# A change to a kernel

A Trainium2 kernel in raw Bass. Each change is traced through the code before it is run; then its result is given, and at the end why.

## The inputs

From the reference program:

~~~python
kernel_name = 'mk_prb_d4_jaxref_r8_578ae8'
~~~

The reference program's inputs, by name, type and shape:

~~~text
L0_attn_x: float32 [8, 512, 128]
L0_attn_Wq: float32 [128, 128]
L0_attn_bq: float32 [128]
L0_attn_Wk: float32 [128, 128]
L0_attn_bk: float32 [128]
L0_attn_Wv: float32 [128, 128]
L0_attn_bv: float32 [128]
L0_attn_temperature: float32 [16, 1, 1]
L0_ffn_w_gate: int32 [384, 128]
L0_ffn_w_up: int32 [384, 128]
L0_ffn_w_down: int32 [128, 384]
L1_attn_Wq: float32 [128, 128]
L1_attn_bq: float32 [128]
L1_attn_Wk: float32 [128, 128]
L1_attn_bk: float32 [128]
L1_attn_Wv: float32 [128, 128]
L1_attn_bv: float32 [128]
L1_attn_Wo: float32 [128, 128]
L1_attn_bo: float32 [128]
L1_ffn_r1_w: float32 [64, 134]
L1_ffn_r1_b: float32 [64]
L1_ffn_r2_w: float32 [32, 64]
L1_ffn_w_up: float32 [32, 512, 128]
L1_ffn_w_down: float32 [32, 128, 256]
L1_ffn_a_up: float32 [16, 256, 128]
L1_ffn_a_down: float32 [16, 128, 128]
L2_attn_Wq: float32 [128, 128]
L2_attn_Wk: float32 [128, 128]
L2_attn_Wv: float32 [128, 128]
L2_attn_Wm1: float32 [32, 128]
L2_attn_bm1: float32 [32]
L2_attn_Wm2: float32 [16, 32]
L2_attn_bm2: float32 [16]
L2_attn_Wproj: float32 [128, 128]
L2_attn_Wfc: float32 [512, 128]
L2_attn_Wcp: float32 [128, 512]
L2_ffn_w_g: float32 [8, 128]
L2_ffn_c_fc: float32 [8, 128, 512]
L2_ffn_c_proj: float32 [8, 512, 128]
L3_attn_Wq: float32 [128, 128]
L3_attn_Wk: float32 [128, 128]
L3_attn_Wv: float32 [128, 128]
L3_attn_Wb: float32 [128, 4]
L3_attn_conv_q_w: float32 [128, 4]
L3_attn_conv_k_w: float32 [128, 4]
L3_attn_conv_v_w: float32 [128, 4]
L3_attn_ms_w3: float32 [128, 3]
L3_attn_ms_w15: float32 [128, 15]
L3_attn_ms_w31: float32 [128, 31]
L3_attn_kernel_mix_w: float32 [96, 32]
L3_attn_channel_mixer_w: float32 [128, 128]
L3_attn_fusion_w1: float32 [140, 256]
L3_attn_fusion_b1: float32 [256]
L3_attn_fusion_w2: float32 [256, 12]
L3_attn_fusion_b2: float32 [12]
L3_attn_o_norm_w: float32 [32]
L3_attn_Wo: float32 [128, 128]
L3_ffn_v_first: float32 [4, 256, 128]
L3_ffn_capital_shares: float32 [3]
L3_ffn_ln1_w: float32 [128]
L3_ffn_ln1_b: float32 [128]
L3_ffn_ln2_w: float32 [128]
L3_ffn_ln2_b: float32 [128]
L3_ffn_Wr: float32 [128, 128]
L3_ffn_Wv: float32 [128, 128]
L3_ffn_Wo: float32 [128, 128]
L3_ffn_Ws: float32 [128, 128]
L3_ffn_K_rwkv: float32 [2, 128, 512]
L3_ffn_V_rwkv: float32 [2, 512, 128]
L3_ffn_conf_rwkv: float32 [2, 128]
L3_ffn_W1: float32 [128, 128]
L3_ffn_W2: float32 [128, 128]
L3_ffn_W3: float32 [128, 128]
L3_ffn_conf_trans: float32 [128]
L3_ffn_w_diff: float32 [128]
L3_ffn_W_aff: float32 [128, 3]
L3_ffn_W_bridge: float32 [128, 128]
~~~

## The kernel

This version passes the check below. Parts that the changes do not touch are left out, as marked.

~~~python
import itertools
from contextlib import ExitStack
import numpy as np
import concourse.bass as bass
from concourse import mybir
F32 = mybir.dt.float32
I32 = mybir.dt.int32
U32 = mybir.dt.uint32
BF16 = mybir.dt.bfloat16
ALU = mybir.AluOpType
ACT = mybir.ActivationFunctionType
AX = mybir.AxisListType
NB, T, C = 8, 512, 128
# ... lines 14 to 18 left out
class Core:
    def __init__(self, nc, ctx):
        self.nc, self.ctx, self.sems = nc, ctx, []
    def sb(self, name, shape, dt=F32):
        return self.ctx.enter_context(self.nc.sbuf_tensor(name, shape, dt))
    def ps(self, name, shape, dt=F32):
        return self.ctx.enter_context(self.nc.psum_tensor(name, shape, dt))
    def sem(self, name):
        self.sems.append(self.nc.alloc_semaphore(name))
        return self.sems[-1]
# ... lines 29 to 37 left out
def layer_norm(nc, g, tag, src, dst, dst_T, scale=1.0, bias=None, by_row=False, ahead=None):
    ctx = ExitStack()
    with ctx:
# ... lines 41 to 43 left out
        ps = k.ps(f"ln{tag}_ps", [128, 3, T])
        var_ready, std_ready, rstd_ready, xn_ready, last_ready, turned, copied = (g.sem(f"ln{tag}_{n}") for n in (
# ... lines 46 to 50 left out
        with nc.Block() as block:
# ... lines 52 to 72 left out
            def _(a):
                a.wait_ge(var_ready, 1)
                a.activation(std[:], var[:], ACT.Sqrt).then_inc(std_ready, 1)
                for b in range(NB):
                    a.wait_ge(turned, b + 1)
# ... lines 78 to 81 left out
            def _(pe):
                for b in range(NB):
# ... lines 84 to 90 left out
                    m.then_inc(turned, 1)
# ... lines 92 to 110 left out
def spill_left(sp, rows, parts, sem):
    for part, t, n in LEFT_COPIES:
        sp.dma_start(rows[:, t:t + n], parts[:, part].unsqueeze(1).broadcast_to([128, n, T])).then_inc(sem, 16)
# ... lines 114 to 120 left out
def attention0(nc, g, w):
    ctx = ExitStack()
    with ctx:
# ... lines 124 to 134 left out
        with c1:
            k1 = Core(nc, c1)
# ... lines 137 to 146 left out
            with nc.Block() as block:
# ... lines 148 to 173 left out
                def _(v):
# ... lines 175 to 184 left out
                    def second(b):
# ... lines 186 to 189 left out
                        v.tensor_tensor(rest[:, s], KV[:, s], parts[:, b % NR, 0], ALU.subtract).then_inc(S["second_rest"], 1)
                    def third(b):
                        s = b % 2
                        v.wait_ge(S["second_cast"], b + 1)
                        v.tensor_tensor(rest[:, s], rest[:, s], parts[:, b % NR, 1], ALU.subtract).then_inc(S["third_rest"], 1)
# ... lines 195 to 204 left out
                def _(a):
                    def first(b):
# ... lines 207 to 209 left out
                        a.copy(parts[:, b % NR, 0], KV[:, b % 2]).then_inc(S["first_cast"], 1)
                    a.wait_ge(g.a0_loaded, 7 * 16)
                    first(0)
                    for b in range(NB):
# ... lines 214 to 218 left out
                        a.copy(parts[:, b % NR, 1], rest[:, s]).then_inc(S["second_cast"], 1)
# ... lines 220 to 232 left out
        ps_s = [k.ps(f"a0_scores{i}", [128, 2, T]) for i in range(3)]
        ps_o = [k.ps(f"a0_out{i}", [128, T]) for i in range(2)]
        S = {n: g.sem(f"a0_{n}") for n in (
            "zeroed", "scores_ready", "max_ready", "exp_ready", "scale_ready", "used", "added")}
# ... lines 237 to 247 left out
        with nc.Block() as block:
# ... lines 249 to 255 left out
            def _(v):
# ... lines 257 to 272 left out
                def add_out(b, s):
                    v.wait_ge(S["used"], b * NRD + NRD)
                    xr = g.X[:, b].rearrange("p r c -> p (r c)")
                    v.tensor_tensor(xr, xr, ps_o[s][:], ALU.add).then_inc(S["added"], 1)
# ... lines 277 to 342 left out
def ffn0(nc, g, w):
    NH = 3
    ctx = ExitStack()
    with ctx:
# ... lines 347 to 353 left out
        ps_o = [k.ps(f"f0_o{i}", [128, T]) for i in range(2)]
        S = {n: g.sem(f"f0_{n}") for n in ("weights", "gu", "sig", "h", "out", "added")}
        with nc.Block() as block:
            @block.vector
            def _(v):
# ... lines 359 to 365 left out
                def add(b):
                    v.wait_ge(S["out"], b + 1)
                    xb = g.X[:, b].rearrange("p r c -> p (r c)")
                    v.tensor_tensor(xb, xb, ps_o[b % 2][:], ALU.add).then_inc(S["added"], 1)
# ... lines 370 to 416 left out
def project1(nc, g, weights, weights_loaded, rows_q, rows_k, v_rows, scatter):
    c1 = ExitStack()
    with c1:
        k1 = Core(nc, c1)
# ... lines 421 to 425 left out
        ps_r = [k1.ps(f"a1_proj{i}", [128, 2, T]) for i in range(2)]
        ps_v = [k1.ps(f"a1_proj_v{i}", [128, T]) for i in range(2)]
        S = {n: g.sem(f"a1p_{n}") for n in ("projected", "rot_read", "v_done", "v_read",
                                            "parts_ready")}
# ... lines 430 to 487 left out
def attention_rows1(nc, k, w, rows_q, rows_k, v_rows):
    KR = HD * TERMS
    A = {"bo": k.sb("a1_bo", [128, C]), "Wo": k.sb("a1_Wo", [128, 2, C]), "pickZ": k.sb("a1_pickZ", [128, 16]),
         "Qh": k.sb("a1_Qh", [128, 2, 8, T], BF16), "Kh": k.sb("a1_Kh", [128, 2, 8, T], BF16),
         "Vb": k.sb("a1_V", [128, 2, R, C]),
         "loaded": nc.alloc_semaphore("a1_loaded"), "ones": nc.alloc_semaphore("a1_ones"),
         "v_loaded": [nc.alloc_semaphore(f"a1_v_loaded{s}") for s in range(2)],
         "rows": [[nc.alloc_semaphore(f"a1_rows{s}{hf}") for hf in range(2)] for s in range(2)]}
# ... lines 496 to 503 left out
    def ahead(sp):
        load(sp, 0, 0, 0)
        load(sp, 0, 0, 1)
        for x in range(2):
            for n in range(3):
                p = 64 * x + KR + n
                sp.dma_start(A["Kh"][p:p + 1].rearrange("o s p t -> o (s p) t"), w["ones_row"]).then_inc(A["ones"], 16)
        load_v(sp, 0, 0)
        sp.dma_start(A["bo"][:], w["L1_attn_bo"].unsqueeze(0).broadcast_to([128, C])).then_inc(A["loaded"], 16)
        sp.dma_start(A["Wo"][:], w["L1_Wo"]).then_inc(A["loaded"], 16)
        sp.dma_start(A["pickZ"][:], w["L1_pickZ"]).then_inc(A["loaded"], 16)
        load(sp, 1, 1, 0)
    A["load"], A["load_v"], A["ahead"] = load, load_v, ahead
    return A
def attend1(nc, g, A, gather):
# ... lines 519 to 525 left out
    with ctx:
# ... lines 527 to 540 left out
        ps_s = [k.ps(f"a1_scores{i}", [128, T]) for i in range(2)]
        ps_o = k.ps("a1_out", [128, T])
        ps_p = k.ps("a1_proj", [128, T])
        S = {n: g.sem(f"a1_{n}") for n in (
            "v_ready", "first_scores", "max_ready", "max_turned", "max_copied",
            "max_split", "max_spilled", "max_moved", "scores_ready", "exp_ready", "used", "oz_copied", "z_turned",
            "rz_ready", "rz_wide", "spread", "out_ready", "y_ready", "y_read", "bo_added")}
# ... lines 548 to 559 left out
        with nc.Block() as block:
# ... lines 561 to 706 left out
            def _(a):
                def copy_max(m, first=False):
# ... lines 709 to 711 left out
                    a.copy(maxT[:], ps_p[0:NM, 0:128]).then_inc(S["max_copied"], 1)
                def copy_out(m, hf):
                    a.wait_ge(S["used"], (m + 1) * NRD)
                    a.copy(OZ[:, hf], ps_o[:]).then_inc(S["oz_copied"], 1)
# ... lines 716 to 871 left out
def turn_rows(nc, g, tag, src, dst, E):
    ctx = ExitStack()
    with ctx:
        k = Core(nc, ctx)
        ps = [k.ps(f"{tag}_turned{i}", [E, T]) for i in range(3)]
        turned, read_a, read_v = (g.sem(f"{tag}_{n}") for n in ("turned", "read_a", "read_v"))
        def spread(b):
            return (dst[:, b].rearrange("e (p r) -> e r p", r=R), ps[b % 3][:].rearrange("e (r p) -> e r p", r=R))
        with nc.Block() as block:
            @block.tensor
            def _(pe):
                for b in range(NB):
# ... lines 884 to 887 left out
                    m.then_inc(turned, 1)
            @block.scalar
            def _(a):
                for b in range(0, NB, 2):
                    a.wait_ge(turned, b + 1)
                    out, in_ = spread(b)
                    a.copy(out, in_).then_inc(read_a, 1)
            @block.vector
            def _(v):
                for b in range(1, NB, 2):
                    v.wait_ge(turned, b + 1)
                    out, in_ = spread(b)
                    v.tensor_copy(out, in_).then_inc(read_v, 1)
def route1(nc, g, w, tops, idx_put, idx_get, ahead):
# ... lines 902 to 905 left out
    with ctx:
        k = Core(nc, ctx)
        NT = NB * R
# ... lines 909 to 917 left out
        with c1:
            k1 = Core(nc, c1)
# ... lines 920 to 929 left out
            S = {n: g.sem(f"f1_{n}") for n in ("loaded", "abs_ready", "sums", "roots", "stats_ready", "turned", "stT_ready",
# ... lines 931 to 933 left out
            with nc.Block() as block:
# ... lines 935 to 969 left out
                def _(a):
                    def features(b):
                        a.wait_ge(S["turned"], b + 1)
                        if b >= 2:
                            a.wait_ge(S["h_done"], b - 1)
                        a.copy(stT[:, b % 2], ps_t[b % 2][:]).then_inc(S["stT_ready"], 1)
# ... lines 976 to 994 left out
                def _(pe):
                    def turn(b):
# ... lines 997 to 1002 left out
                        m.then_inc(S["turned"], 1)
# ... lines 1004 to 1029 left out
        with c2:
# ... lines 1031 to 1034 left out
            with nc.Block() as block:
                @block.vector
                def _(v):
                    v.tensor_reduce(q[:], P[:], AX.X, ALU.max)
                    v.drain()
                    v.tensor_tensor(P[:], P[:], bc(q[:], SH), ALU.subtract).then_inc(sub, 1)
# ... lines 1041 to 1066 left out
        with c3:
            k3 = Core(nc, c3)
            NQ = 4
            LQ = NTOK // NQ
            ST = k3.sb("f1_ST", [NE, NB, T])
            turn_rows(nc, g, "f1_score", P[:].rearrange("p (b r) e -> p b r e", r=R), ST, NE)
            SQ, eqm, pre, D = (k3.sb(f"f1_{n}", [128, LQ]) for n in ("SQ", "eqm", "pre", "D"))
# ... lines 1074 to 1078 left out
            ps_c = k3.ps("f1_ps_c", [128, 4])
# ... lines 1080 to 1082 left out
            with nc.Block() as block:
# ... lines 1084 to 1091 left out
                def _(v):
# ... lines 1093 to 1130 left out
                    v.scalar_tensor_tensor(D[:], pre[:], off[:], D[:], ALU.add, ALU.mult).then_inc(S["D_ready"], 1)
# ... lines 1132 to 1144 left out
                def _(pe):
                    pe.wait_ge(S["spread"], 7 * 16)
                    with pe.Fori(0, 30) as i:
                        pe.wait_ge(S["count_ready"], i + 1)
                        pe.matmul(ps_c[:, 0:1], fold[:], cnt[:], start=True, stop=True).then_inc(S["folded"], 1)
# ... lines 1150 to 1160 left out
def experts1(nc, g, w, ahead):
# ... lines 1162 to 1165 left out
    with ctx:
# ... lines 1167 to 1180 left out
        S = {n: g.sem(f"f1e_{n}") for n in ("x_turned", "xT_ready", "gu_done", "sg_ready", "h_ready", "y_done", "y_ready")}
        loaded = [g.sem(f"f1e_loaded{i}") for i in range(NL)]
        adapter = [g.sem(f"f1e_adapter{i}") for i in range(NL // 2)]
        stored = [g.sem(f"f1e_stored{i}") for i in range(NL)]
        with nc.Block() as block:
# ... lines 1186 to 1244 left out
            def _(v):
                def turned(e):
# ... lines 1247 to 1267 left out
            def _(a):
                def out(e):
# ... lines 1270 to 1272 left out
                    a.copy(ye[:, e % NL].rearrange("p h c -> p (h c)"), ps_y[0:HALF, e % 2, 0:2 * C]).then_inc(S["y_ready"], 1)
# ... lines 1274 to 1290 left out
def layer1(nc, g, w):
    ctx = ExitStack()
    with ctx:
# ... lines 1294 to 1300 left out
        weights_loaded = nc.alloc_semaphore("a1_weights_loaded")
# ... lines 1302 to 1324 left out
def route2(nc, g, w, tops, idx_put, idx_get, mix):
    NE, CAP = 8, int(1.25 * NTOK * 2 / 8)
    NT = NB * R
    KE = 2 * NE
    ctx = ExitStack()
    with ctx:
# ... lines 1331 to 1338 left out
        with c1:
            k1 = Core(nc, c1)
            eq, rest = k1.sb("f2_eq", [128, NT, NE]), k1.sb("f2_rest", [128, NT, NE])
            ps_l = [k1.ps(f"f2_ps_l{i}", [128, NT // 2, NE]) for i in range(2)]
            S = {n: g.sem(f"f2_{n}") for n in ("loaded", "mix_loaded", "logits", "gap_ready", "exp_ready")}
            with nc.Block() as block:
# ... lines 1345 to 1351 left out
                def _(v):
# ... lines 1353 to 1358 left out
                    v.tensor_tensor(q[:], tops[1][:], tops[0][:], ALU.subtract).then_inc(S["gap_ready"], 1)
# ... lines 1360 to 1382 left out
        with c3:
# ... lines 1384 to 1393 left out
            ps_c = k3.ps("f2_ps_c", [KE, 1])
            S = {n: g.sem(f"f2p_{n}") for n in ("loaded", "total_ready", "off_ready", "D_ready", "D_turned",
                                                "hid_done", "hid_ready", "made", "taken")}
            flat = HT[:].rearrange("e b t -> e (b t)")
            with nc.Block() as block:
# ... lines 1399 to 1445 left out
                def _(pe):
# ... lines 1447 to 1470 left out
                    pe.matmul(ps_c[:], after[:], total[:], start=True, stop=True).then_inc(S["off_ready"], 1)
# ... lines 1472 to 1499 left out
        S = {n: g.sem(f"f2e_{n}") for n in ("x_turned", "xT_ready", "h_done", "r_ready", "h_ready",
                                            "y_done", "y_ready", "free")}
# ... lines 1502 to 1603 left out
def scan2(nc, g, mix, yT, scatter):
    ORDER = (0, 2, 4, 6, 1, 3, 5, 7)
    NT = len(ORDER)
    ctx = ExitStack()
    with ctx:
# ... lines 1609 to 1611 left out
        state = k.sb("a2_state", [128, NT, T])
# ... lines 1613 to 1617 left out
        S = {n: g.sem(f"a2_{n}") for n in ("gated", "expanded", "k_read", "kv_done", "scanned", "state_ready", "picked",
                                           "y_read")}
        with nc.Block() as block:
            @block.tensor
            def _(pe):
                def expand(b, n):
# ... lines 1624 to 1628 left out
                    if i >= 2:
                        pe.wait_ge(S["kv_done"], i - 1)
                        pe.wait_ge(S["scanned"], i - 1)
                        pe.wait_ge(S["state_ready"], i - 1)
# ... lines 1633 to 1637 left out
                def add_up(b, half):
                    pe.wait_ge(S["state_ready"], b * NT + half * 4 + 4)
# ... lines 1640 to 1655 left out
            def _(a):
                def copy(i):
                    a.wait_ge(S["expanded"], i + 1)
                    if i >= 2:
                        a.wait_ge(S["kv_done"], i - 1)
                    a.copy(gk_e[:, i % 2], ps_k[:]).then_inc(S["k_read"], 1)
# ... lines 1662 to 1672 left out
            def _(v):
# ... lines 1674 to 1678 left out
                def run(b, n):
# ... lines 1680 to 1685 left out
                    v.tensor_tensor(state[:, n], state[:, n], ps_q[i % 2][:], ALU.mult).then_inc(S["state_ready"], 1)
# ... lines 1687 to 1699 left out
def finish2(nc, g, weights, weights_loaded, yT, gather):
# ... lines 1701 to 1704 left out
    with ctx:
# ... lines 1706 to 1716 left out
        S = {n: g.sem(f"a2m_{n}") for n in ("y_done", "p_done", "p_read", "sq_ready", "y_added", "f_done",
                                            "f_read", "h_ready", "m_done", "m_added")}
        got = [g.sem(f"f2_got{b}") for b in range(NB)]
        with nc.Block() as block:
# ... lines 1721 to 1770 left out
            def _(a):
                def taken(b):
# ... lines 1773 to 1775 left out
                    a.copy(ypT[:, b % 2], ps_p[:]).then_inc(S["p_read"], 1)
# ... lines 1777 to 1826 left out
def layer2(nc, g, w):
    ctx = ExitStack()
    with ctx:
# ... lines 1830 to 1855 left out
        weights_loaded = nc.alloc_semaphore("a2_weights_loaded")
# ... lines 1857 to 1862 left out
def ffn3(nc, g, w):
    NT = NB * R
    NF = 4
    ctx = ExitStack()
    with ctx:
# ... lines 1868 to 1873 left out
        weights_loaded = nc.alloc_semaphore("f3_weights_loaded")
        mix_loaded = nc.alloc_semaphore("f3_mix_loaded")
        c1 = ExitStack()
        with c1:
            k1 = Core(nc, c1)
            rows = k1.sb("f3_rows", [128, NB, R, C])
            km = Core(nc, ExitStack())
            W = km.sb("f3_W", [C, 5, C])
# ... lines 1882 to 1886 left out
            layer_norm(nc, g, "3a", g.XN, rows, HT, scale=ln_cols[:, 0:1], bias=ln_cols[:, 1:2], by_row=True,
                       ahead=load_weights)
            Ws2 = km.sb("f3_Ws2", [C, C])
            rg, pr = km.sb("f3_rg", [C, 2, T]), km.sb("f3_pr", [C, 2, T])
            ps_r, ps_v, ps_s, ps_o = ([km.ps(f"f3_ps_{n}{i}", [128, T]) for i in range(2)] for n in "rvso")
            S = {n: g.sem(f"f3_{n}") for n in ("w_done", "w_ready", "r_done", "v_done", "s_done", "r_ready",
                                               "sg_ready", "p_ready", "o_done", "o_read")}
            with nc.Block() as block:
                @block.tensor
                def _(pe):
                    def inputs(b):
# ... lines 1898 to 1901 left out
                        pe.matmul(ps_r[i][:], W[:, 0], x, start=True, stop=True).then_inc(S["r_done"], 1)
                        pe.matmul(ps_v[i][:], W[:, 1], x, start=True, stop=True).then_inc(S["v_done"], 1)
                        pe.matmul(ps_s[i][:], Ws2[:], x, start=True, stop=True).then_inc(S["s_done"], 1)
                    def outputs(b):
                        pe.wait_ge(S["p_ready"], b + 1)
                        if b >= 2:
                            pe.wait_ge(S["o_read"], b - 1)
# ... lines 1909 to 1913 left out
                    pe.matmul(ps_o[0][:, 0:C], W[:, 3], W[:, 4], start=True, stop=True).then_inc(S["w_done"], 1)
# ... lines 1915 to 1921 left out
                def _(a):
                    for b in range(NB):
# ... lines 1924 to 1927 left out
                        a.activation(rg[:, i], ps_r[i][:], ACT.Sigmoid).then_inc(S["r_ready"], 1)
                        a.wait_ge(S["s_done"], b + 1)
                        a.activation(SG[:, b], ps_s[i][:], ACT.Sigmoid).then_inc(S["sg_ready"], 1)
                @block.vector
                def _(v):
# ... lines 1933 to 1939 left out
                    def add(b):
                        v.wait_ge(S["o_done"], b + 1)
                        v.tensor_tensor(g.XN[:, b], g.XN[:, b], ps_o[b % 2][:].rearrange("p (r c) -> p r c", r=R), ALU.add
                                        ).then_inc(S["o_read"], 1)
# ... lines 1944 to 1946 left out
                    v.wait_ge(S["w_done"], 1)
                    v.tensor_copy(Ws2[:], ps_o[0][:, 0:C]).then_inc(S["w_ready"], 1)
# ... lines 1949 to 1956 left out
def experts3(nc, g, weights, weights_loaded, SG, HT):
# ... lines 1958 to 1960 left out
    with ctx:
# ... lines 1962 to 1973 left out
        S = {n: g.sem(f"f3e_{n}") for n in ("bids_done", "conf_ready", "bids_read", "h_done", "g_ready", "relu_ready", "h_ready",
                                            "y_done", "yT_ready", "turned", "added")}
        with nc.Block() as block:
            @block.tensor
            def _(pe):
# ... lines 1979 to 2012 left out
                def turn(b, e):
# ... lines 2014 to 2020 left out
                    m.then_inc(S["turned"], 1)
# ... lines 2022 to 2039 left out
            def _(a):
# ... lines 2041 to 2050 left out
                def evict(b, e):
                    j = 3 * b + e
                    a.wait_ge(S["y_done"], j + 1)
                    if j >= 2:
                        a.wait_ge(S["turned"], j - 1)
                    a.copy(yT[:, j % 2], ps_y[j % 2][:]).then_inc(S["yT_ready"], 1)
# ... lines 2057 to 2067 left out
            def _(v):
# ... lines 2069 to 2076 left out
                def winners(b):
# ... lines 2078 to 2095 left out
                    v.tensor_tensor(w_, w_, top[:].unsqueeze(2).broadcast_to([128, R, 3]), ALU.is_equal)
# ... lines 2097 to 2100 left out
                def add(b, e):
                    j = 3 * b + e
                    v.wait_ge(S["turned"], j + 1)
# ... lines 2104 to 2121 left out
def attention3(nc, g, w):
    k = Core(nc, ExitStack())
    NC3 = T // 32
    with k.ctx:
        VT = k.sb("a3_VT", [C, NB, PAD3 + T])
        MS = k.sb("a3_MS", [C, NB, T])
        spill = {n: nc.dram_tensor(f"a3_spill_{n}", (NB, 128, m * T), F32, kind="Internal").ap()
                 for n, m in (("q", 1), ("ka", 2), ("vk", 2))}
        taps = k.sb("a3_taps", [C, 3 + 15 + 31])
        MK2 = k.sb("a3_MK2", [C, C])
# ... lines 2132 to 2137 stand in the diff
            kw = Core(nc, ExitStack())
            consts = [kw.sb("a3_W", [C, 4, C]), kw.sb("a3_cwr", [128, 3, 4, C]), kw.sb("a3_MKT", [C, 3, C]),
                      kw.sb("a3_CM", [C, C]), taps, kw.sb("a3_hm8", [128, 2, 8]), kw.sb("a3_sp8", [8, 2, 128]),
                      kw.sb("a3_low", [128, 32]), kw.sb("a3_incl", [128, 32])]
            consts_loaded = nc.alloc_semaphore("a3_consts_loaded")
            def load_consts(sp):
                for t, src in zip(consts, (w["L3_Wqkvb"], w["L3_cwr"].unsqueeze(0).broadcast_to([128, 3, 4, C]), w["L3_MKT"],
                                           w["L3_attn_channel_mixer_w"], w["L3_taps"], w["L3_hm8"], w["L3_sp8"],
                                           w["L3_low"], w["L3_incl32"])):
                    sp.dma_start(t[:], src).then_inc(consts_loaded, 16)
# ... lines 2148 to 2157 stand in the diff
EARLY3 = 5
def tap_sum(v, VT, taps, D, b, s):
    x, tap = VT[:, b, PAD3 - s:PAD3 - s + T], taps[:, 18 + MS3 - 1 - s:18 + MS3 - s]
# ... lines 2161 to 2166 stand in the diff
    with ctx:
        k = Core(nc, ctx)
        W, cwr, MKT, CM, taps, hm8, sp8, low, incl = consts
        We = k.sb("a3_We", [C, 3, 4, C])
        MK = k.sb("a3_MK", [C, 3, C])
        small = k.sb("a3_small", [8, 1])
        sg, y, sq = k.sb("a3_sg", [C, 3, T]), k.sb("a3_y", [C, 2, 2, T]), k.sb("a3_sq", [C, 2, T])
        beta, kb, vb = (k.sb(f"a3_{n}", [C, T]) for n in ("beta", "kb", "vb"))
        nrm, rs = k.sb("a3_nrm", [8, T]), k.sb("a3_rs", [8, T])
        ka, vk = k.sb("a3_ka", [C, 2, 2, T]), k.sb("a3_vk", [C, 2, 2, T])
# ... lines 2177 to 2181 left out
        S = {n: g.sem(f"a3a_{n}") for n in (
            "mk_done", "mk_read", "we_ready", "proj_done", "beta_done", "beta_ready", "sig_ready", "y_ready", "sq_ready",
            "sums_done", "roots_ready", "rs_ready", "spread_done", "normed", "kb_ready", "hc_ready", "quads_done",
            "masked")}
        spilled = [g.sem(f"a3a_spilled{i}") for i in range(2)]
        NSP = 7 * 16
        NLD = 9 * 16
        with nc.Block() as block:
            @block.sync
            def _(sp):
                def spill_chunks(b):
                    s = b % 2
                    sp.wait_ge(S["masked"], b + 1)
                    sp.dma_start(spill["ka"][b], ka[:, s].rearrange("p a t -> p (a t)")).then_inc(spilled[s], 16)
                    for h in range(4):
                        sp.dma_start(mats[b, h].rearrange("n c e -> c n e"),
                                     A[32 * h:32 * h + 32, s].rearrange("c (n e) -> c n e", e=32)
                                     ).then_inc(spilled[s], 16)
                for b in range(NB):
# ... lines 2201 to 2204 left out
                    sp.dma_start(spill["q"][b], y[:, s, 0]).then_inc(spilled[s], 16)
                    sp.dma_start(spill["vk"][b], vk[:, s].rearrange("p a t -> p (a t)")).then_inc(spilled[s], 16)
# ... lines 2207 to 2210 left out
            def _(pe):
# ... lines 2212 to 2234 left out
                def quads(b):
# ... lines 2236 to 2238 left out
                    for out, left, right in ((ps_a, kb[:], y[:, s, 1]), (ps_l, y[:, s, 1], y[:, s, 0])):
                        for n in range(NC3):
                            cs = slice(32 * n, 32 * n + 32)
                            for h in range(4):
                                hs = slice(32 * h, 32 * h + 32)
                                m = pe.matmul(out[hs, cs], left[hs, cs], right[hs, cs], start=True, stop=True)
                    m.then_inc(S["quads_done"], 1)
                pe.wait_ge(consts_loaded, NLD)
# ... lines 2247 to 2291 left out
            def _(v):
# ... lines 2293 to 2308 left out
                def tap(n, s):
                    col = OFF[n] + SIZE[n] - 1 - s
                    if n == 2:
                        v.tensor_scalar(G[:, s], MK[:, n], taps[:, col:col + 1], None, ALU.mult)
                    else:
                        v.scalar_tensor_tensor(G[:, s], MK[:, n], taps[:, col:col + 1], G[:, s], ALU.mult, ALU.add)
                v.memset(VT[:, :, 0:PAD3], 0.0)
                v.memset(small[:], 1e-6)
                v.wait_ge(consts_loaded, NLD)
                for n in range(3):
                    m = v.tensor_tensor(We[:, n], cwr[:, n], W[:, n].unsqueeze(1).broadcast_to([C, 4, C]), ALU.mult)
# ... lines 2320 to 2325 left out
                v.tensor_copy(MK2[:], MK[:, 2])
                for b in range(NB):
# ... lines 2328 to 2343 left out
                    v.tensor_tensor(vb[:], VT[:, b, PAD3:PAD3 + T], beta[:], ALU.mult)
                    v.wait_ge(S["spread_done"], b + 1)
                    v.tensor_tensor(y[:, s], y[:, s], ps_n[:], ALU.mult).then_inc(S["normed"], 1)
                    v.drain()
                    v.tensor_tensor(kb[:], y[:, s, 1], beta[:], ALU.mult).then_inc(S["kb_ready"], 1)
                    v.transpose(vk[:, s, 0], vb[:])
                    v.transpose(ka[:, s, 0], y[:, s, 1])
                    v.drain()
# ... lines 2352 to 2358 stand in the diff
    with ctx:
        k = Core(nc, ctx)
        M = k.sb("a3_M", [128, NG, CH, CH])
        MT = k.sb("a3_MT", [128, NG, CH, CH])
        prod = k.sb("a3_prod", [128, NG * (CH // 2) * (CH // 2)])
        ps_m = [k.ps(f"a3_ps_m{i}", [C, T]) for i in range(2)]
        S = {n: g.sem(f"a3b_{n}") for n in ("loaded", "solved", "stored", "ms_done", "ms_read")}
        with nc.Block() as block:
            @block.sync
            def _(sp):
# ... lines 2369 to 2374 stand in the diff
                                 MT[:, t].rearrange("p e c -> p (e c)")).then_inc(S["stored"], 16)
                sp.wait_ge(S["stored"], NG * 16)
            @block.vector
            def _(v):
                for b in range(NB):
                    tap_sum(v, VT, taps, D, b, MIXED3)
                v.wait_ge(S["loaded"], NG * 16)
                for j in range(1, CH - 1):
                    n = CH - 1 - j
                    pv = prod[:, 0:NG * n * j].rearrange("p (t i e) -> p t i e", i=n, e=j)
                    v.tensor_tensor(pv, M[:, :, j + 1:CH, j].unsqueeze(3).broadcast_to([128, NG, n, j]),
                                    M[:, :, j, 0:j].unsqueeze(2).broadcast_to([128, NG, n, j]), ALU.mult)
# ... lines 2387 to 2393 left out
                for s in range(MIXED3 + 1, MIXED3 + EARLY3):
                    for b in range(NB):
                        tap_sum(v, VT, taps, D, b, s)
                    v.drain()
            @block.tensor
            def _(pe):
                for b in range(NB):
                    if b >= 2:
                        pe.wait_ge(S["ms_read"], b - 1)
                    for s in range(MIXED3):
                        m = pe.matmul(ps_m[b % 2][:], G[:, s], VT[:, b, PAD3 - s:PAD3 - s + T], start=(s == 0),
                                      stop=(s == MIXED3 - 1))
                    m.then_inc(S["ms_done"], 1)
            @block.scalar
            def _(a):
# ... lines 2409 to 2425 stand in the diff
        with c1:
            k1 = Core(nc, c1)
# ... lines 2428 to 2459 stand in the diff
                            cs = slice(256 * p + 32 * n, 256 * p + 32 * n + 32)
                            for hs in heads:
                                m = pe.matmul(ps_u[p][hs, n], invT[hs, s, 8 * p + n], vk[hs, s, :, cs], start=True,
                                              stop=True)
# ... lines 2464 to 2470 stand in the diff
                            pe.wait_ge(S["o_read"], i - 1)
                        for n in range(8):
                            cs = slice(256 * p + 32 * n, 256 * p + 32 * n + 32)
                            for hs in heads:
                                pe.matmul(ps_w[p][hs, n], uw[hs, p, n, 32:64], ka[hs, s, :, cs], start=True, stop=True)
# ... lines 2476 to 2486 stand in the diff
                        a.wait_ge(S["u_done"], i + 1)
                        if i >= 2:
                            a.wait_ge(S["w_done"], i - 1)
                        a.copy(uw[:, i % 2], ps_u[i % 2][:]).then_inc(S["u_read"], 1)
                    solved(0)
                    for i in range(NHB):
# ... lines 2493 to 2573 stand in the diff
        k = Core(nc, ctx)
        W1x, W1f = k.sb("a3f_W1x", [C, 256]), k.sb("a3f_W1f", [12, 256])
        b1 = k.sb("a3f_b1", [128, 2])
        W2, b2 = k.sb("a3f_W2", [128, 2, 12]), k.sb("a3f_b2", [128, 12])
        nw, Wo = k.sb("a3f_nw", [C, 1]), k.sb("a3f_Wo", [C, C])
        eps = k.sb("a3f_eps", [128, 1])
        br = k.sb("a3f_br", [128, 2, 3, T])
# ... lines 2581 to 2592 left out
        ps_o, ps_y = k.ps("a3f_ps_o", [C, T]), k.ps("a3f_ps_y", [128, T])
        S = {n: g.sem(f"a3d_{n}") for n in (
            "loaded", "wo_ready", "turned", "br_ready", "F_ready", "F_turned", "FT_ready", "h_done", "h_ready", "l_done",
            "l_read", "diff_ready", "exp_ready", "o_ready", "sq_ready", "ss_ready", "root_ready", "on_ready", "o_turned", "oT_ready",
            "y_done", "y_read")}
        NLD = 7 * 16
        def heads(x):
            return x.rearrange("p (m d) -> p m d", d=32)
        def by_row(x):
            return x.rearrange("c (p r) -> c r p", r=R)
        with nc.Block() as block:
            @block.sync
            def _(sp):
                for t, src in ((W1x, w["L3_W1x"]), (W1f, w["L3_W1f"]), (b1, w["L3_b1"]), (W2, w["L3_W2"]),
                               (b2, w["L3_attn_fusion_b2"].unsqueeze(0).broadcast_to([128, 12])), (nw, w["L3_nw"]),
                               (Wo, w["L3_attn_Wo"])):
                    sp.dma_start(t[:], src).then_inc(S["loaded"], 16)
            @block.tensor
            def _(pe):
                def turn(b):
                    for n, x in enumerate((MS[:, b], OT[:, b], VT[:, b, PAD3:PAD3 + T])):
                        i = 3 * b + n
                        if i >= 2:
# ... lines 2616 to 2626 stand in the diff
                        pe.wait_ge(S["h_ready"], b)
                    for c in range(2):
                        pe.matmul(ps_h[:, c].rearrange("f (r p) -> f r p", r=R), W1x[:, c * 128:(c + 1) * 128],
                                  by_row(g.XT[:, b]), start=True, stop=False)
                def turn_features(b):
                    pe.wait_ge(S["F_ready"], b + 1)
                    if b:
                        pe.wait_ge(S["FT_ready"], b)
                    for r in range(R):
                        m = pe.transpose(ps_f[:, r * 128:(r + 1) * 128], F[:, r].rearrange("p n h -> p (n h)"), g.ident[:])
# ... lines 2637 to 2651 left out
                def turn_out(b):
# ... lines 2653 to 2655 left out
                    for r in range(R):
                        m = pe.transpose(ps_o[:, r * 128:(r + 1) * 128], o[:, r * 128:(r + 1) * 128], g.ident[:])
                    m.then_inc(S["o_turned"], 1)
# ... lines 2659 to 2666 left out
                pe.wait_ge(S["loaded"], NLD)
# ... lines 2668 to 2687 left out
            def _(a):
                def branches(b):
                    if b >= 2:
                        a.wait_ge(S["o_ready"], b - 1)
                    for n in range(3):
                        i = 3 * b + n
                        a.wait_ge(S["turned"], i + 1)
                        a.copy(br[:, b % 2, n], ps_t[i % 2][:]).then_inc(S["br_ready"], 1)
# ... lines 2696 to 2707 left out
                def out_turned(b):
                    a.wait_ge(S["o_turned"], b + 1)
                    if b:
                        a.wait_ge(S["y_done"], b)
                    a.copy(oT[:], ps_o[:]).then_inc(S["oT_ready"], 1)
                a.wait_ge(S["loaded"], NLD)
# ... lines 2714 to 2735 left out
            def _(v):
# ... lines 2737 to 2749 left out
                v.wait_ge(S["loaded"], NLD)
                v.tensor_scalar(Wo[:], Wo[:], nw[:], None, ALU.mult).then_inc(S["wo_ready"], 1)
                features(0)
                for b in range(NB):
# ... lines 2754 to 2756 left out
                    v.tensor_tensor(lg[:].rearrange("p (r h) n -> p r (h n)", r=R),
                                    ps_l[:].rearrange("p (r h) n -> p r (h n)", r=R),
                                    b2[:].unsqueeze(1).broadcast_to([128, R, 12]), ALU.add).then_inc(S["l_read"], 1)
# ... lines 2760 to 2775 left out
                    if b:
                        v.wait_ge(S["o_turned"], b)
# ... lines 2778 to 2793 left out
def build(nc, w, out):
    ctx = ExitStack()
    with ctx:
# ... lines 2797 to 2800 left out
        g.ident = g.sb("ident", [128, 128])
# ... lines 2802 to 2808 left out
        g.a0_loaded = nc.alloc_semaphore("a0_loaded")
        g.f0_weights = [g.sb(f"f0_wi{n}", [C, 3 * 128], I32) for n in range(3)]
        g.f0_loaded = nc.alloc_semaphore("f0_loaded")
        g.ln_cols = g.sb("f3_ln_cols", [C, 4])
        zeroed = g.sem("zeroed")
        g.slots_zeroed = nc.alloc_semaphore("slots_zeroed")
        until_l2 = ctx.enter_context(ExitStack())
        zeros = Core(nc, until_l2).sb("zeros", [128, 1280])
        loaded = g.sem("loaded")
        x_loaded = [g.sem(f"x_loaded{i}") for i in range(4)]
        x_rows = "b (p r) c -> p b (r c)"
        with nc.Block() as block:
# ... lines 2821 to 2827 left out
            def _(sp):
                for i in range(4):
                    bs = slice(2 * i, 2 * i + 2)
                    sp.dma_start(g.X[:, bs].rearrange("p b r c -> p b (r c)"),
                                 w["L0_attn_x"][bs].rearrange(x_rows, r=R)).then_inc(x_loaded[i], 16)
                sp.dma_start(g.ident[:], w["identity"]).then_inc(loaded, 16)
# ... lines 2834 to 2875 left out
def layout(inputs):
# ... lines 2877 to 2901 left out
    turned = [(np.arange(C) - 32 * n) % C for n in range(4)]
# ... lines 2903 to 2978 left out
~~~

## The check

Each version is built for the chip and then run in the instruction-level simulator with its race detector on. The run must end, and the outputs must be finite and agree with the reference within bounds. A version can fail by a data race, a semaphore race, a deadlock, NaN or inf, wrong values, a read of memory that it has not written, or a refusal by the build. The simulator fills memory that was never written with NaN and refuses most reads of bytes that still belong to an earlier tile. The race detector takes semaphore waits and drains, with what follows from them, as order. Queue order serves between TensorE's matmuls and transposes, except in the row-tile case below; on another engine it does not order a compute instruction's write after an earlier compute instruction's read, whatever the distance. It also counts as data races, when nothing orders them, two engines on one PSUM bank and 32-partition quadrant, reads included; two matmuls from different row tiles of one tiling mode into one bank and quadrant; and two Pool instructions in which different Q7 cores both read or both write the same 16 partitions, the cores being counted from each operand's start partition. A wait on an engine's compute instruction covers its earlier compute instructions. Most reads of SBUF or PSUM bytes last written under another tensor's name are refused, padding included.

## Change 1, to the kernel above

~~~diff
--- before.py
+++ after.py
@@ -2132,6 +2132,11 @@
         D = k.sb("a3_D", [C, NB, T])
         mats = nc.dram_tensor("a3_mats", (NB, 4, NC3, 32, 32), F32, kind="Internal").ap()
         invs = nc.dram_tensor("a3_invs", (NB, 4, NC3, 32, 32), F32, kind="Internal").ap()
+        ring = [k.sb(f"a3_{n}", [128, RING3, 2, T]) for n in ("lka", "lvk")]
+        ring_loaded = nc.alloc_semaphore("a3_ring_loaded")
+        def load_ring(sp):
+            for b in range(RING3):
+                load_chunks3(sp, spill, ring, b, ring_loaded)
         cg = ExitStack()
         with cg:
             G = Core(nc, cg).sb("a3_G", [C, MIXED3, C])
@@ -2148,10 +2153,11 @@
             layer_norm(nc, g, "3", g.X, g.XN, g.XT, ahead=load_consts)
             chunk_inputs3(nc, g, consts, consts_loaded, VT, G, MK2, spill, mats)
             kw.ctx.close()
-            solve_and_convolve3(nc, g, VT, G, taps, MS, D, mats, invs)
+            solve_and_convolve3(nc, g, VT, G, taps, MS, D, mats, invs, load_ring)
         OT = k.sb("a3_OT", [C, NB, T])
-        chunk_scan3(nc, g, w, OT, spill, invs, VT, taps, D)
-        fusion3(nc, g, w, VT, MS, D, MK2, OT)
+        chunk_scan3(nc, g, w, OT, spill, invs, VT, taps, D, MS, MK2, ring, ring_loaded)
+        fusion3(nc, g, w, VT, MS, OT)
+RING3 = 3
 MS3 = 31
 PAD3 = MS3 - 1
 MIXED3 = 15
@@ -2161,6 +2167,11 @@
     if s == MIXED3:
         return v.tensor_scalar(D[:, b], x, tap, None, ALU.mult)
     return v.scalar_tensor_tensor(D[:, b], x, tap, D[:, b], ALU.mult, ALU.add)
+def load_chunks3(sp, spill, ring, b, sem):
+    ka, vk = ring
+    s = b % RING3
+    sp.dma_start(vk[:, s].rearrange("p a t -> p (a t)"), spill["vk"][b]).then_inc(sem, 16)
+    sp.dma_start(ka[:, s].rearrange("p a t -> p (a t)"), spill["ka"][b]).then_inc(sem, 16)
 def chunk_inputs3(nc, g, consts, consts_loaded, VT, G, MK2, spill, mats):
     NC3 = T // 32
     ctx = ExitStack()
@@ -2352,7 +2363,7 @@
                     v.transpose(vk[:, s, 1], kb[:]).then_inc(S["hc_ready"], 1)
                     v.drain()
                 masks(NB - 1)
-def solve_and_convolve3(nc, g, VT, G, taps, MS, D, mats, invs):
+def solve_and_convolve3(nc, g, VT, G, taps, MS, D, mats, invs, ahead):
     NG = NB * 4 * (T // 32) // 128
     CH = 32
     ctx = ExitStack()
@@ -2369,6 +2380,7 @@
                 for t in range(NG):
                     sp.dma_start(M[:, t].rearrange("p c e -> p (c e)"),
                                  mats.rearrange("(t b) h n c e -> t (b h n) (c e)", b=2)[t]).then_inc(S["loaded"], 16)
+                ahead(sp)
                 for t in range(NG):
                     sp.wait_ge(S["solved"], t + 1)
                     sp.dma_start(invs.rearrange("(t b) h n e c -> t (b h n) (e c)", b=2)[t],
@@ -2409,17 +2421,19 @@
                 for b in range(NB):
                     a.wait_ge(S["ms_done"], b + 1)
                     a.copy(MS[:, b], ps_m[b % 2][:]).then_inc(S["ms_read"], 1)
-def chunk_scan3(nc, g, w, OT, spill, invs, VT, taps, D):
+def chunk_scan3(nc, g, w, OT, spill, invs, VT, taps, D, MS, MK2, ring, ring_loaded):
     NC3 = T // 32
     NHB = 2 * NB
     ctx = ExitStack()
     with ctx:
         k = Core(nc, ctx)
-        AT, QW, BN = (k.sb(f"a3_{n}", [128, NB, NC3, 32]) for n in ("AT", "QW", "BN"))
-        q, invT = k.sb("a3_lq", [128, 2, T]), k.sb("a3_linvT", [128, 2, NC3, 32])
-        ka, vk = k.sb("a3_lka", [128, 2, 2, T]), k.sb("a3_lvk", [128, 2, 2, T])
+        AQ = k.sb("a3_AQ", [128, NB, 2, NC3, 32])
+        BT = k.sb("a3_BT", [128, NB, NC3, 32])
+        ka, vk = ring
+        invT = k.sb("a3_linvT", [128, RING3, NC3, 32])
         uw = k.sb("a3_uw", [128, 2, 8, 64])
         St = k.sb("a3_state", [128, 2, NB, 32])
+        turned = k.sb("a3_turned", [128, NB, 32])
         eye = k.sb("a3_eye", [128, 32])
         OTn = OT[:].rearrange("p b (n c) -> p b n c", c=32)
         c1 = ExitStack()
@@ -2428,32 +2442,37 @@
             ps_u = [k1.ps(f"a3_ps_u{i}", [128, 8, 64]) for i in range(2)]
             ps_w = [k1.ps(f"a3_ps_w{i}", [128, 8, 64]) for i in range(2)]
             ps_o = [k1.ps(f"a3_ps_o{i}", [128, 8, 64]) for i in range(2)]
-            S = {n: g.sem(f"a3c_{n}") for n in ("const", "u_done", "u_read", "w_done", "w_read", "o_turned", "o_read")}
-            loaded = [g.sem(f"a3c_loaded{i}") for i in range(2)]
-            NLD = 7 * 16
+            ps_c = [k1.ps(f"a3_ps_c{i}", [C, T]) for i in range(2)]
+            S = {n: g.sem(f"a3c_{n}") for n in ("const", "u_done", "u_read", "w_done", "w_read", "o_read", "tapped",
+                                                "conv_done", "q_loaded", "conv_read")}
+            inv_loaded = [g.sem(f"a3c_inv_loaded{i}") for i in range(RING3)]
+            loaded = [g.sem(f"a3c_loaded{i}") for i in range(RING3)]
             with nc.Block() as block:
                 @block.sync
                 def _(sp):
-                    sp.dma_start(eye[:], w["L3_eye32"]).then_inc(S["const"], 16)
                     for b in range(NB):
-                        s = b % 2
-                        if b >= 2:
-                            sp.wait_ge(S["w_done"], 2 * b - 2)
-                            sp.wait_ge(S["w_read"], 2 * b - 2)
-                        sp.dma_start(vk[:, s].rearrange("p a t -> p (a t)"), spill["vk"][b]).then_inc(loaded[s], 16)
+                        s = b % RING3
+                        if b >= RING3:
+                            sp.wait_ge(S["w_done"], 2 * (b - RING3) + 2)
+                            sp.wait_ge(S["w_read"], 2 * (b - RING3) + 2)
                         for h in range(4):
                             sp.dma_start(invT[32 * h:32 * h + 32, s], invs[b, h].rearrange("n e c -> e n c")
-                                         ).then_inc(loaded[s], 16)
-                        sp.dma_start(ka[:, s].rearrange("p a t -> p (a t)"), spill["ka"][b]).then_inc(loaded[s], 16)
-                        sp.dma_start(q[:, s], spill["q"][b]).then_inc(loaded[s], 16)
+                                         ).then_inc(inv_loaded[s], 16)
+                        if b == 0:
+                            sp.dma_start(eye[:], w["L3_eye32"]).then_inc(S["const"], 16)
+                        sp.dma_start(AQ[:, b, 1].rearrange("p n c -> p (n c)"), spill["q"][b]).then_inc(S["q_loaded"], 16)
+                        if b >= RING3:
+                            load_chunks3(sp, spill, ring, b, loaded[s])
                 @block.tensor
                 def _(pe):
                     heads = [slice(32 * h, 32 * h + 32) for h in range(4)]
                     def solve(i):
                         b, p = divmod(i, 2)
-                        s = b % 2
+                        s = b % RING3
                         if p == 0:
-                            pe.wait_ge(loaded[s], (b // 2 + 1) * NLD)
+                            pe.wait_ge(inv_loaded[s], (b // RING3 + 1) * 4 * 16)
+                            if b >= RING3:
+                                pe.wait_ge(loaded[s], b // RING3 * 2 * 16)
                         if i >= 2:
                             pe.wait_ge(S["u_read"], i - 1)
                         for n in range(8):
@@ -2464,7 +2483,7 @@
                         m.then_inc(S["u_done"], 1)
                     def step_matrices(i):
                         b, p = divmod(i, 2)
-                        s = b % 2
+                        s = b % RING3
                         pe.wait_ge(S["u_read"], i + 1)
                         if i >= 2:
                             pe.wait_ge(S["w_read"], i - 1)
@@ -2476,11 +2495,19 @@
                             for hs in heads:
                                 m = pe.matmul(ps_o[p][hs, n], uw[hs, p, n, 0:32], ka[hs, s, :, cs], start=True, stop=True)
                         m.then_inc(S["w_done"], 1)
+                    def convolve(b):
+                        pe.wait_ge(S["tapped"], b + 1)
+                        if b >= 2:
+                            pe.wait_ge(S["conv_read"], b - 1)
+                        pe.matmul(ps_c[b % 2][:], MK2[:], D[:, b], start=True, stop=True).then_inc(S["conv_done"], 1)
+                    pe.wait_ge(ring_loaded, RING3 * 2 * 16)
                     solve(0)
                     for i in range(NHB):
                         if i + 1 < NHB:
                             solve(i + 1)
                         step_matrices(i)
+                        if i >= 5 and i % 4 in (1, 2):
+                            convolve((i - 5) // 4 * 2 + i % 4 - 1)
                 @block.scalar
                 def _(a):
                     def solved(i):
@@ -2493,81 +2520,86 @@
                         b, p = divmod(i, 2)
                         if i + 1 < NHB:
                             solved(i + 1)
-                        a.wait_ge(S["o_turned"], i + 1)
+                        a.wait_ge(S["w_done"], i + 1)
+                        a.copy(BT[:, b, 8 * p:8 * p + 8], ps_o[p][:, :, 0:32])
                         a.copy(OTn[:, b, 8 * p:8 * p + 8], ps_o[p][:, :, 32:64]).then_inc(S["o_read"], 1)
                 @block.vector
                 def _(v):
-                    late = [(s, b) for s in range(MIXED3 + EARLY3, MS3) for b in range(NB)]
+                    late = [(s, b) for j in range(0, NB, 2) for s in range(MIXED3 + EARLY3, MS3) for b in (j, j + 1)]
                     v.wait_ge(S["const"], 16)
                     for i in range(NHB):
                         b, p = divmod(i, 2)
+                        for s, c in late[len(late) * i // NHB:len(late) * (i + 1) // NHB]:
+                            if c % 2 == 0:
+                                v.drain()
+                            m = tap_sum(v, VT, taps, D, c, s)
+                            if s == MS3 - 1:
+                                m.then_inc(S["tapped"], 1)
                         v.wait_ge(S["w_done"], i + 1)
-                        v.transpose(BN[:, b, 8 * p:8 * p + 8], ps_o[p][:, :, 0:32]).then_inc(S["o_turned"], 1)
-                        v.tensor_tensor(AT[:, b, 8 * p:8 * p + 8], eye[:].unsqueeze(1).broadcast_to([128, 8, 32]),
+                        ns = slice(8 * p, 8 * p + 8)
+                        v.tensor_tensor(AQ[:, b, 0, ns], eye[:].unsqueeze(1).broadcast_to([128, 8, 32]),
                                         ps_w[p][:, :, 0:32], ALU.subtract)
-                        v.tensor_tensor(QW[:, b, 8 * p:8 * p + 8],
-                                        q[:, b % 2, 256 * p:256 * p + 256].rearrange("p (n c) -> p n c", c=32),
-                                        ps_w[p][:, :, 32:64], ALU.subtract).then_inc(S["w_read"], 1)
-                        for s, c in late[len(late) * i // NHB:len(late) * (i + 1) // NHB]:
-                            if c == 0:
-                                v.drain()
-                            tap_sum(v, VT, taps, D, c, s)
+                        if p == 0:
+                            v.wait_ge(S["q_loaded"], NB * 16 if b >= NB - RING3 else (b + RING3) * 16)
+                        v.tensor_tensor(AQ[:, b, 1, ns], AQ[:, b, 1, ns], ps_w[p][:, :, 32:64], ALU.subtract
+                                        ).then_inc(S["w_read"], 1)
+                        if i >= 6 and i % 4 in (2, 3):
+                            c = (i - 6) // 4 * 2 + i % 4 - 2
+                            v.wait_ge(S["conv_done"], c + 1)
+                            v.tensor_tensor(MS[:, c], MS[:, c], ps_c[c % 2][:], ALU.add).then_inc(S["conv_read"], 1)
                         if p:
                             pair_statistics(v, g, g.XN, b)
-        ps_s = [k.ps(f"a3_ps_s{i}", [128, 2, 4, 32]) for i in range(2)]
-        ps_r = [k.ps(f"a3_ps_r{i}", [128, NB, 32]) for i in range(2)]
-        S = {n: g.sem(f"a3s_{n}") for n in ("out_done", "out_read")}
+        ps_s = [k.ps(f"a3_ps_s{i}", [128, NB, 64]) for i in range(2)]
+        ps_c = [k.ps(f"a3_ps_d{i}", [C, T]) for i in range(2)]
+        S = {n: g.sem(f"a3s_{n}") for n in ("out_read", "conv_done")}
         moved = [g.sem(f"a3s_moved{i}") for i in range(2)]
         state_ready = [g.sem(f"a3s_state_ready{i}") for i in range(2)]
+        LATE = {4: NB - 2, 6: NB - 1}
         with nc.Block() as block:
             @block.tensor
             def _(pe):
-                def state(n, b):
-                    return BN[:, b, 0] if n == 1 else St[:, n % 2, b]
                 def move(n, f):
-                    if n >= 2:
-                        pe.wait_ge(state_ready[f], n - 1)
-                    for b in range(4 * f, 4 * f + 4):
-                        for h in range(4):
-                            hs = slice(32 * h, 32 * h + 32)
-                            m = pe.matmul(ps_s[f][hs, n % 2, b - 4 * f], AT[hs, b, n], state(n, b)[hs], start=True,
-                                          stop=True)
-                    m.then_inc(moved[f], 1)
-                def read(n, f):
-                    if n == NC3 - 1:
-                        pe.wait_ge(state_ready[f], n - 1)
+                    pe.wait_ge(state_ready[f], n)
                     if f == 0 and n >= 3:
                         pe.wait_ge(S["out_read"], n - 2)
                     for b in range(4 * f, 4 * f + 4):
                         for h in range(4):
                             hs = slice(32 * h, 32 * h + 32)
-                            m = pe.matmul(ps_r[n % 2][hs, b], state(n, b)[hs], QW[hs, b, n], start=True, stop=True)
-                    if f:
-                        m.then_inc(S["out_done"], 1)
+                            m = pe.matmul(ps_s[n % 2][hs, b], St[hs, n % 2, b], AQ[hs, b, :, n], start=True, stop=True)
+                    m.then_inc(moved[f], 1)
                 for n in range(1, NC3):
-                    if n < NC3 - 1:
-                        move(n, 0)
-                        move(n, 1)
-                    read(n, 0)
-                    read(n, 1)
+                    move(n, 0)
+                    move(n, 1)
+                    if n in LATE:
+                        b = LATE[n]
+                        pe.matmul(ps_c[b % 2][:], MK2[:], D[:, b], start=True, stop=True).then_inc(S["conv_done"], 1)
             @block.vector
             def _(v):
                 def advance(n, f):
                     bs = slice(4 * f, 4 * f + 4)
                     v.wait_ge(moved[f], n)
-                    if n >= 3:
-                        v.wait_ge(S["out_done"], n - 1)
-                    v.tensor_tensor(St[:, (n + 1) % 2, bs], BN[:, bs, n], ps_s[f][:, n % 2], ALU.add
-                                    ).then_inc(state_ready[f], 1)
+                    v.tensor_tensor(turned[:, bs], BT[:, bs, n], ps_s[n % 2][:, bs, 0:32], ALU.add)
+                    v.drain()
+                    v.transpose(St[:, (n + 1) % 2, bs], turned[:, bs]).then_inc(state_ready[f], 1)
                 def output(n):
-                    v.wait_ge(S["out_done"], n)
-                    v.tensor_tensor(OTn[:, :, n], OTn[:, :, n], ps_r[n % 2][:], ALU.add).then_inc(S["out_read"], 1)
+                    v.tensor_tensor(OTn[:, :, n], OTn[:, :, n], ps_s[n % 2][:, :, 32:64], ALU.add
+                                    ).then_inc(S["out_read"], 1)
+                for f in range(2):
+                    bs = slice(4 * f, 4 * f + 4)
+                    v.transpose(St[:, 1, bs], BT[:, bs, 0]).then_inc(state_ready[f], 1)
                 for n in range(1, NC3):
                     if n < NC3 - 1:
                         advance(n, 0)
                         advance(n, 1)
+                    else:
+                        v.wait_ge(moved[0], n)
+                        v.wait_ge(moved[1], n)
                     output(n)
-def fusion3(nc, g, w, VT, MS, D, MK2, OT):
+                    if n - 1 in LATE:
+                        b = LATE[n - 1]
+                        v.wait_ge(S["conv_done"], b - NB + 3)
+                        v.tensor_tensor(MS[:, b], MS[:, b], ps_c[b % 2][:], ALU.add)
+def fusion3(nc, g, w, VT, MS, OT):
     NH = 4 * R
     ctx = ExitStack()
     with ctx:
@@ -2616,11 +2648,7 @@
                             pe.wait_ge(S["br_ready"], i - 1)
                         for r in range(R):
                             out = ps_t[i % 2][:, r * 128:(r + 1) * 128]
-                            if n == 0:
-                                pe.matmul(out, by_row(x)[:, r], g.ident[:], start=True, stop=False)
-                                m = pe.matmul(out, by_row(D[:, b])[:, r], MK2[:], start=False, stop=True)
-                            else:
-                                m = pe.transpose(out, by_row(x)[:, r], g.ident[:])
+                            m = pe.transpose(out, by_row(x)[:, r], g.ident[:])
                         m.then_inc(S["turned"], 1)
                 def hidden_x(b):
                     if b:
~~~

### Trace

1. Hunks in order.
- attention3: adds SBUF `ring` (`a3_lka`, `a3_lvk`, [128,3,2,512]), semaphore `ring_loaded`, and `load_ring`.
- Calls: `load_ring` goes to `solve_and_convolve3`; `chunk_scan3` gains MS, MK2, ring; `fusion3` loses D, MK2; `RING3 = 3`.
- `load_chunks3`: two DMAs of `spill["vk"][b]`, `spill["ka"][b]` into slot b % 3.
- solve: `ahead(sp)` after the M loads.
- scan, buffers: `AQ`, `BT`, `turned` replace AT, QW, BN, q; `invT` has 3 slots.
- scan, first block: PSUM `ps_c`; semaphores `tapped`, `conv_done`, `q_loaded`, `conv_read`, `inv_loaded[3]`, `loaded[3]`; q loads straight into `AQ[:, b, 1]`.
- TensorE: slot b % 3, new `convolve`, a wait on `ring_loaded`.
- ScalarE: waits `w_done`, copies both halves of `ps_o`.
- VectorE: `late` reordered by pairs, new `q_loaded` wait, MS add.
- Second block: `ps_s` [128,8,64] by n % 2, merged matmul, late convolutions.
- fusion3: plain transpose of MS.

2. `q_loaded`. One semaphore takes every q load:
`sp.dma_start(AQ[:, b, 1]..., spill["q"][b]).then_inc(S["q_loaded"], 16)`.
The wait is `v.wait_ge(S["q_loaded"], NB * 16 if b >= NB - RING3 else (b + RING3) * 16)`.
Sync, by trip: b = 0, 1, 2 issue q0, q1, q2 with no wait. Trip b = 3 first waits `w_done >= 2` and `w_read >= 2`. Trip b = 4 waits for 4, trip b = 7 for 10.
VectorE b = 0 waits for 48. Can q3 add to that count? q3 needs `w_read >= 2`, which comes from i = 1, after the wait at i = 0. So only q0 to q2 can contribute, and 48 is their full total. Closed.
VectorE b = 1 (i = 2) waits for 64. q3 is issued after `w_read >= 2`, already given at i = 1, so no cycle. q4 needs `w_read >= 4`, from i = 3, after this wait. So 64 is exactly q0 to q3.
VectorE b = 4 (i = 8) waits for 112: q6 needs `w_read >= 8` (i = 7), q7 needs 10 (i = 9). Exact again.
b = 5, 6, 7 wait for 128; q7 needs `w_read >= 10`, given at i = 9 before the wait at i = 10. The Trainium skill, DMA: Bandwidth & Descriptors, warns that a shared semaphore can be filled by a later DMA; here every waited value is the total of all DMAs that can be issued by then.

3. `inv_loaded`, `loaded`, `ring_loaded`. `ring_loaded` receives 3 × 2 × 16 = 96 and TensorE waits for 96. Batch b waits `inv_loaded[s] >= (b // 3 + 1) * 64`: b = 0 gives 64, b = 3 gives 128, b = 6 gives 192. The loads for b + 3 follow `w_done >= 2b + 2`, which follows solve(2b), so each value is exact. `loaded[s]`: b = 3 waits 32, b = 6 waits 64, b = 7 waits 64; b = 5 waits 32. Slot reuse: the b = 3 loads overwrite slot 0 after `w_done >= 2`, which covers solve(0), solve(1) and both step_matrices of batch 0. The ring loads read `spill`, written in the preceding block; the drain of `spilled` there lies in lines left out. `eye` still has its own `const` wait.

4. Taps and convolution. `late` has 4 × 11 × 2 = 88 entries; trip i takes [88i // 16, 88(i+1) // 16): 0–5, 5–11, 11–16, 16–22. Pair j ends at i = 3, 7, 11, 15, so `tapped` reaches 2, 4, 6, 8 there. Each entry with even c is preceded by `v.drain()`, so a drain lies between two writes of the same `D[:, c]`. `convolve` runs at i = 5, 6, 9, 10, 13, 14 for b = 0 to 5. convolve(0) needs `tapped >= 1` (VectorE i = 3, before its `w_done` wait). convolve(2) at i = 9 needs `tapped >= 3` (i = 7) and `conv_read >= 1` (i = 6). convolve(5) at i = 14 needs `tapped >= 6` (i = 11) and `conv_read >= 4` (i = 11). The adds run at i = 6, 7, 10, 11, 14, 15 for c = 0 to 5; the add at i = 6 needs convolve(0) from TensorE i = 5. No cycle forms, and `ps_c[c % 2]` is rewritten only after its read.

5. `ps_o`, `ps_w` banks. ScalarE alone reads `ps_o[p]` after `w_done`, VectorE alone reads `ps_w[p]`. TensorE rewrites them after `w_read >= i - 1` and `o_read >= i - 1`; the increment on the second copy covers the BT copy. PSUM in this block is 8 banks of 2 KiB: `ps_u`, `ps_w`, `ps_o`, `ps_c`, two each. It fits, and `c1` closes before the next four.

6. Second block, `ps_s`. Each `ps_s[i]` is 8 × 64 × 4 = 2048 bytes per partition, one bank. Both halves f = 0 and f = 1 of step n now write bank `ps_s[n % 2]`; before, the bank went by f. Step n = 1:
- TensorE move(1, 0) waits `state_ready[0] >= 1`, writes columns of b = 0 to 3 in `ps_s[1]` on all four quadrants, increments `moved[0]`.
- TensorE move(1, 1) waits only `state_ready[1] >= 1`, met by the second prologue transpose, and writes b = 4 to 7 in `ps_s[1]`.
- VectorE advance(1, 0) waits `moved[0] >= 1` and reads `ps_s[1][:, 0:4, 0:32]` on all 128 partitions.
Does anything order that read against move(1, 1)? VectorE has waited only on `moved[0]`, so move(1, 1) is not ordered before the read. TensorE in move(1, 1) has waited on `state_ready[1] >= 1`, an increment that precedes advance(1, 0); the `out_read` wait applies only for f == 0 and n >= 3. So the read is not ordered before the writes either. The columns are disjoint, but the Trainium skill, PSUM — Partial Sum Buffer, states that two engines collide on one bank and quadrant even at different addresses, and the check counts this as a data race. The pair repeats at every n up to 14: move(n, 1) waits `state_ready[1] >= n`, from advance(n − 1, 1), which precedes advance(n, 0).

7. Remaining places. Matmuls of different h use different quadrants, so no row-tile clash arises. move(n, 0) reuses its bank after `out_read >= n - 2`; move(n, 1) follows it in TensorE order. `turned[:, bs]` is rewritten at n + 1 after `moved[f] >= n + 1`, which follows `state_ready[f] >= n + 1` from the transpose that read it. output(n) follows both `moved` waits. Late convolutions: n = 4 gives b = 6, waited at n = 5 for 1; n = 6 gives b = 7, waited for 2; separate banks. Values: `MK2.T @ D` added to MS and then transposed equals the removed `D.T @ MK2` term. SBUF: the ring adds 24 KiB during `chunk_inputs3` and the solve; the total cannot be formed from the printed lines. The moving operand `AQ[hs, b, :, n]` has the same [32, 2, 32] form as `ka[hs, s, :, cs]`, element steps within the partition.

8. Weighing. The first block's semaphores close by count, and no deadlock was found. A refusal for SBUF space is possible but not shown. The unordered TensorE write and VectorE read on bank `ps_s[1]` at n = 1 exist on every schedule. The forecast is a data race, a PSUM bank conflict in the second block of `chunk_scan3`.

Verdict before the run: it fails with a data race (chance of passing: 4 in 100).

### Result

The version failed with a data race.

~~~text
PsumBankConflict: PSUM bank conflict (core 0): DVE READ(a3_ps_s1) and the earlier PE WRITE(a3_ps_s1) both use PSUM bank 1, partitions 0-31, and nothing orders them: the earlier instruction is PE instruction #7856 and engine DVE is only synchronized with PE instructions through #7843.
Prior Instruction I-18333 :  PE Matmult out=[dt.float32@a3_ps_s1_set+448:[[512, 32], [1, 64]]] in=[dt.float32@a3_AQ_set+7200:[[8192, 32], [512, 2], [1, 32]], dt.float32@a3_state_set+480:[[512, 32], [1, 32]]] start_tensor_calc=True stop_tensor_calc=True tile_size=(32, 32) tile_position=(0, 0) 
Current Instruction I-18833 : DVE TensorTensor wait:S[a3s_moved0]>=1 out=[dt.float32@a3_turned_set:[[256, 128], [1, 128]]] in=[dt.float32@a3_BT_set+32:[[4096, 128], [512, 4], [1, 32]], dt.float32@a3_ps_s1_set:[[512, 128], [64, 4], [1, 32]]] op=AluOpType.add 
~~~

## Trying a fix

Step 6 found this fault: PE #7856 writes bank 1 (`a3_ps_s1`) in move(1, 1), while the DVE add of advance(1, 0) waits only for `a3s_moved0` >= 1, which covers PE through #7843. Each `advance` must wait for both halves, as `output` already does.

~~~diff
--- before.py
+++ after.py
@@ -2578,5 +2578,6 @@
                 def advance(n, f):
                     bs = slice(4 * f, 4 * f + 4)
-                    v.wait_ge(moved[f], n)
+                    v.wait_ge(moved[0], n)
+                    v.wait_ge(moved[1], n)
                     v.tensor_tensor(turned[:, bs], BT[:, bs, n], ps_s[n % 2][:, bs, 0:32], ALU.add)
                     v.drain()
~~~

All writes of step n now precede each read of `ps_s[n % 2]`. Step n + 1 uses the other bank, and move(n + 2, 0) waits for `out_read` >= n. No cycle arises: move(n, 1) needs only advance(n - 1, 1), already issued. No count or space total changes. The run reached the second block, so its first block and the SBUF total held; what is left is a fault in later lines, such as `fusion3` or the values. Chance of passing: 88 in 100.

The patched version passed the check.

The pass confirms the cure in the simulator; the patched version was not run on a chip. It gives up the overlap of `advance(n, 0)` with `move(n, 1)`. "Each `advance` must wait for both halves" is too strong: separate banks for the two halves of both `ps_s[0]` and `ps_s[1]`, four in all, would do too. Even in the shared bank a wait for `moved[1]` >= n alone is enough, because `move(n, 1)` follows `move(n, 0)` on TensorE; in `advance(n, 1)` the added wait for `moved[0]` orders nothing new. "as `output` already does" is loose: `output` holds no wait and follows earlier ones. "needs only advance(n - 1, 1)" is false: `move(n, 1)` also queues behind `move(n, 0)` and its waits.

## Why change 1 failed

The rule, from the check and the Trainium skill, PSUM — Partial Sum Buffer: accesses of two engines to one bank and quadrant must be ordered, even at disjoint columns. In the kernel before the change, `ps_s[f]` gave each half its own bank, so a wait on `moved[f]` was enough. A chip would be harmed when the accesses overlap: the skill reports `PSUM_COLLISION` and wrong reads (not run on a chip).

The trace in hindsight. Step 6 decided it, and its sizing of `ps_s[i]` at one bank holds. Step 3 left the drain of `spilled` to left-out lines. Step 7 could not form the SBUF total. The patched version changes only the waits in `advance`, so in the simulator the SBUF space, the shared `q_loaded` counts, the ring loads and the moved `MK2` product all hold. The trace named no second fault, and none showed.

To carry over. When a change re-indexes a PSUM tile so that two halves with separate semaphores land in one 2 KiB bank and quadrant, check whether the reader of one half is ordered against TensorE's writes of the other. Disjoint columns in the same bank and quadrant give no protection.
